# Transformer block with masked cross-attention and a GELU MLP

A Trainium2 kernel in Tile, and a series of changes to it. Each change is traced through the code, then its result is given.

The main loop takes p from 0 to 31, one pass for each half of the queries of 16 head groups (four batches of four groups), and `block` computes scores, softmax and the transposed probabilities that `copies` and `attend` consume. Between these steps `fill` runs queued work: projections of later groups, normalisations, and the MLP products of batch 0 and of the first half of batch 1's hidden units, most of them as seven-product Strassen-Winograd multiplications. The MLP weights stream into slots 8 to 15 of `pbt`; `load_mlp` refills a slot once `count[1]`, the number of product units issued, has passed the last use recorded for the weight in it. `fc_sums` forms weight sums in the two buffers of `wsum` and in half of one weight of each pair, and saves those of batch 0 in `sums_dram`, from which `load_wa` reloads them for the products of `last_mlps`. Semaphores are generated from the order in which the code issues reads and writes of the same bytes, so correctness rests on that order and on the slot numbers.

## The inputs

The reference program's inputs, by name, type and shape:

~~~text
x: float32 [4, 512, 512]
ctx_2048: float32 [4, 512, 512]
mask_BxS2_bf1: bool [4, 512]
L0_xattn_ln1_w: float32 [512]
L0_xattn_ln1_b: float32 [512]
L0_xattn_q_w: float32 [512, 512]
L0_xattn_q_b: float32 [512]
L0_xattn_k_w: float32 [512, 512]
L0_xattn_k_b: float32 [512]
L0_xattn_v_w: float32 [512, 512]
L0_xattn_v_b: float32 [512]
L0_xattn_cproj_w: float32 [512, 512]
L0_xattn_cproj_b: float32 [512]
L0_xattn_ln2_w: float32 [512]
L0_xattn_ln2_b: float32 [512]
L0_xattn_fc_w: float32 [512, 2048]
L0_xattn_fc_b: float32 [2048]
L0_xattn_proj_w: float32 [2048, 512]
L0_xattn_proj_b: float32 [512]
~~~

## The kernel

This version passes the check below. Parts that the changes do not touch are left out, as marked.

~~~python
from contextlib import ExitStack
import numpy as np
import concourse.bass as bass
import concourse.tile as tile
from concourse import mybir
from concourse.bass import ts
from concourse.masks import make_identity
from concourse._compat import with_exitstack
F32 = mybir.dt.float32
U8 = mybir.dt.uint8
AF = mybir.ActivationFunctionType
ALU = mybir.AluOpType
PSUM = bass.MemoryType.PSUM
FMAX = float(np.finfo(np.float32).max)
EPS = 1e-5
P = 128
B, L, D, H = 4, 512, 512, 16
HD = D // H
INNER = 4 * D
NT = L // P
ND = D // P
NG = ND
HG = H // NG
NF = INNER // P
NQ = 4
FQ = NF // NQ
NI = P // HD
NW = B * NG
SPLIT = 1
FIRST = 2
IN_G = (1, 3, 5, 7)
IN_XE = (25, 27, 29, 31)
SINGLE = 10
FOUND1, FOUND5, COPIED = ((0, 0),), ((0, 0), (0, 3)), ((0, 3),)
BY_ROW = ((1, 1), (1, 3))
BY_ACT = ((1, 2),)
NORM_ACT = BY_ACT + ((2, 0), (2, 1))
MW = 8
WARM = 9
PW = 2 * NT * HG * HD
LN1W, LN1B, QB, KB, LN2W, LN2B, FCB = 0, 4, 8, 12, 16, 20, 24
NVEC = 24 + NF
@with_exitstack
def xattn_block(ctx: ExitStack, tc: tile.TileContext, x, rawT, encT, mask, q_w, k_w, v_w, c_w, fc_w, p_w, vecs, rows, out):
    nc = tc.nc
    scale = float(np.float32(1.0) / np.sqrt(HD).astype(np.float32))
    def pools(stack, **bufs):
        return [stack.enter_context(tc.tile_pool(name=n, bufs=k)) for n, k in bufs.items()]
    const, keep, tiles, small = pools(ctx, const=1, keep=1, tiles=4, small=4)
    dram = ctx.enter_context(tc.tile_pool(name="dram", bufs=1, space=bass.MemoryType.DRAM))
    att = ctx.enter_context(ExitStack())
    one, two, five = pools(att, one=1, two=2, five=5)
    banks = [ctx.enter_context(tc.tile_pool(name=n, bufs=4, space=PSUM)) for n in ("ps_acc", "ps_last")]
    ctx.enter_context(tc.manual_schedule())
    ident = const.tile([P, P], F32, tag="ident", name="ident")
    vec = const.tile([P, NVEC], F32, tag="vec", name="vec")
    row = const.tile([P, 3, D], F32, tag="row", name="row")
    m8 = one.tile([P, L], U8, tag="m8", name="m8")
    nhalf = const.tile([P, NT], F32, tag="nhalf", name="nhalf")
    rn, rnT = (const.tile([P, HD], F32, tag=n, name=n) for n in ("rn", "rnT"))
    qb = const.tile([P, NG], F32, tag="qb", name="qb")
    wc = one.tile([P, ND, D], F32, tag="wc", name="wc")
    xe = one.tile([P, NI * (PW + 2 * HD)], F32, tag="xe", name="xe")
    gt = const.tile([P, NI * (PW + 2 * HD)], F32, tag="gt", name="gt")
    eT, xT = (xe[:, i * ND * L : (i + 1) * ND * L].rearrange("p (d l) -> p d l", d=ND) for i in range(2))
    gT = [gt[:, i * FQ * L : (i + 1) * FQ * L].rearrange("p (k l) -> p k l", k=FQ) for i in range(2)]
    pbt = const.tile([P, NF * D], F32, tag="pbt", name="pbt")
    ptt = const.tile([P, 3 * (NF // 2) * (D // 2)], F32, tag="ptt", name="ptt")
    pb = pbt.rearrange("p (c i n) -> p c i n", c=NF // 2, i=2)
    pt = ptt.rearrange("p (s c n) -> p s c n", s=3, c=NF // 2)
    ys = const.tile([P, 3, 2, L // 2], F32, tag="ys", name="ys")
    wsum = const.tile([P, 2, 3, 2, P], F32, tag="wsum", name="wsum")
    hid4 = const.tile([P, NT, D], F32, tag="hid4", name="hid4")
    hid2 = const.tile([P, 2, D], F32, tag="hid2", name="hid2")
    def k_q(w, i):
        n = w % 4 * 2 + i
        return pbt[:, n * D : (n + 1) * D]
    def mlp_w(n):
        n = n % MW + MW
        return pbt[:, n * D : (n + 1) * D]
    def score_tile():
        n = count[2] % 6
        count[2] += 1
        n = n // 2 * 4 + n % 2
        return ptt[:, n * D : (n + 1) * D]
    def score_pair():
        n = (count[2] - 1) % 6 // 2 * 4
        return ptt[:, n * D : (n + 2) * D]
    def kqv_w(w, i):
        n = 4 * i + 2 + (w % 2 if i == 2 or w < SINGLE else 0)
        return ptt[:, n * D : (n + 1) * D].rearrange("p (d f) -> p d f", d=ND)
    S = {"gelu": []}
    count = [0, 0, 0, 0, 0, 0]
    Q = [nc.sync]
    def acc_tile(name):
        n = count[5]
        count[5] += len(banks) > 1
        return banks[n // 4 % len(banks)].tile([P, D], F32, tag="acc", name=name)
    def ln_stat(key, t, src):
        if t == 0:
            S["mv", key] = small.tile([P, NT, 2], F32, tag="mv", name=f"mv{key[0]}_{key[1]}")
        st = small.tile([P, 6], F32, tag="st", name=f"st{key[0]}_{key[1]}_{t}")
        nc.vector.bn_stats(st, src)
        nc.vector.bn_aggr(S["mv", key][:, t, :], st)
    def ln_rs(key):
        ve = small.tile([P, NT], F32, tag="ve", name=f"ve{key[0]}_{key[1]}")
# ... lines 107 to 113 left out
        rs = small.tile([P, NT], F32, tag="rs", name=f"rs{key[0]}_{key[1]}")
        nc.gpsimd.tensor_tensor(rs, ve, nhalf, ALU.pow)
        S["rs", key] = rs
        if key in NORM_ACT:
            nm = small.tile([P, NT], F32, tag="nm", name=f"nm{key[0]}_{key[1]}")
            nc.gpsimd.tensor_tensor(nm, S["mv", key][:, :, 0], rs, ALU.mult)
            nc.gpsimd.tensor_scalar(nm, nm, -1.0, 0.0, ALU.mult, ALU.add)
            S["nm", key] = nm
    def ln_norm(key, t, dst, src):
        if key in NORM_ACT and (key, t) != ((2, 0), 3):
            nc.scalar.activation(
# ... lines 125 to 140 left out
    def queue(b):
        return Q[0] if b else nc.sync
    def load_enc(b):
        for d in range(ND):
            queue(b).dma_start(out=eT[:, d, :], in_=encT[b, ts(d, P), :])
    def load_x(b):
        S["xn", b] = [tiles.tile([P, D], F32, tag="xn", name=f"xn1_{b}_{t}") for t in range(NT)]
        for t in range(NT):
            queue(b).dma_start(out=S["xn", b][t], in_=x[b, ts(t, P), :])
    def ln1(b, part):
        xn = S["xn", b]
        for t in range(NT):
# ... lines 153 to 158 left out
    def load_raw(b):
        S["xn", b] = [tiles.tile([P, L], F32, tag="xn", name=f"raw_{b}_{d}") for d in range(ND)]
        for d in range(ND):
            nc.sync.dma_start(out=S["xn", b][d], in_=rawT[b, ts(d, P), :])
    def store_rn(b):
        nc.vector.transpose(rnT, rn)
        d = S["rn", b] = dram.tile([2, L], F32, tag=f"rn{b}", name=f"rn{b}")
        for i in range(NI):
            nc.sync.dma_start(
                out=d.rearrange("a (t i q) -> i (a t) q", i=NI, q=HD)[i], in_=rnT[i * HD : i * HD + 2 * NT, :]
            )
    def load_rn(b):
        S["rows", b] = [hid2[:, i] for i in range(2)]
        for i in range(2):
            nc.sync.dma_start(out=S["rows", b][i], in_=S["rn", b][i : i + 1, :].broadcast_to([P, L]))
    def ln1_rows(b, *ds):
        for d in ds:
            for i, op in enumerate((ALU.mult, ALU.add)):
                nc.gpsimd.tensor_tensor(S["xn", b][d], S["xn", b][d], S["rows", b][i], op)
    def ln1_affine(b):
        for d in range(ND):
            nc.scalar.activation(
                xT[:, d, :], S["xn", b][d], AF.Identity,
                bias=vec[:, LN1B + d : LN1B + d + 1], scale=vec[:, LN1W + d : LN1W + d + 1],
            )
    def ln1_turn(b, d):
        ln_turn((1, b), d, S["xn", b], xT)
    def load_mask(b, queue):
        queue.dma_start(out=m8, in_=mask[b : b + 1, :].broadcast_to([P, L]))
    def make_mb(b):
        mb = one.tile([P, L], F32, tag="mb", name=f"mb_{b}")
        nc.vector.tensor_scalar(mb, m8, 0.0, FMAX, ALU.is_equal, ALU.mult)
        if b + 1 < B:
            load_mask(b + 1, nc.gpsimd)
        S["mb", b] = mb
    def load_w(w, queue=None, names=("wk", "wq", "wv")):
        if w >= NW:
            return
        g = w % NG
        for i, (n, src) in enumerate((("wk", k_w), ("wq", q_w), ("wv", v_w))):
            if n in names:
                S[n, w] = kqv_w(w, i)
                (queue or Q[0]).dma_start(out=S[n, w], in_=src[:, g, :, :])
    def next_w(w, name):
        if w != SINGLE - 1:
            load_w(w + (2 if w < SINGLE else 1), names=(name,))
    def prep_k(w):
# ... lines 206 to 212 left out
        S["kT", w] = kT
    def prep_q(w):
        b, g = divmod(w, NG)
        qT = k_q(w, 1)
        parts = [slice(0, L)] if w else [slice(0, 2 * P), slice(2 * P, L)]
        for c in parts:
            acc = acc_tile(f"accq_{w}_{c.start}")[:, c]
            for d in range(ND):
                nc.tensor.matmul(acc, S["wq", w][:, d, :], xT[:, d, c], start=(d == 0), stop=(d == ND - 1))
            nc.scalar.activation(qT[:, c], acc, AF.Identity, bias=qb[:, g : g + 1], scale=-scale)
        next_w(w, "wq")
        S["qT", w] = qT
    def prep_v(w):
        b = w // NG
        v = five.tile([P, NT, P], F32, tag="v", name=f"v_{w}")
        acc = acc_tile(f"accv_{w}")
        for t in range(NT):
            for d in range(ND):
                nc.tensor.matmul(
                    acc[:, ts(t, P)], eT[:, d, ts(t, P)], S["wv", w][:, d, :],
                    start=(d == 0), stop=(d == ND - 1),
                )
        load_w(w + 2, names=("wv",))
        nc.scalar.copy(v, acc.rearrange("p (t f) -> p t f", t=NT))
        S["v", w] = v
        if w:
            v_bias(w)
    held_back = []
    def run_(fn):
        fn()
    def prep_v_pair(w, later=False):
        pair = range(w, w + 2)
        for u in pair:
            S["v", u] = five.tile([P, NT, P], F32, tag="v", name=f"v_{u}")
# ... lines 247 to 260 left out
    def v_bias(w):
        v, bias = S["v", w], row[:, 2, ts(w % NG, P)]
        nc.gpsimd.tensor_tensor(v, v, bias[:, None, :].broadcast_to([P, NT, P]), ALU.add)
    def scores(w, qt):
        qT, kT = S["qT", w], S["kT", w]
        S["sc", w, qt] = [acc_tile(f"sc_{w}_{qt}_{h}") for h in range(HG)]
        for h in range(HG):
            r = slice(h * HD, (h + 1) * HD)
            nc.tensor.matmul(S["sc", w, qt][h], qT[r, ts(qt, P)], kT[r, :], start=True, stop=True)
    def soften(w, qt, *heads):
        for h in heads:
            s = score_tile()
            mn = small.tile([P, 1], F32, tag="mn", bufs=2 * HG, name=f"mn_{w}_{qt}_{h}")
# ... lines 274 to 280 left out
    def turn(w, qt, k):
        tb = S["tb", w, qt // 2]
        tv = tb[:, :, :PW].rearrange("p j (a t h q) -> p a h t j q", a=2, t=NT, h=HG)
        nc.vector.transpose(tv[:, qt % 2, 2 * k : 2 * k + 2], S["ps", w, qt, k])
    def block(w, half, fill, pairs, mid):
        q0, q1 = 2 * half, 2 * half + 1
        if half == 0:
            S["sums", w] = small.tile([P, NT, HG], F32, tag="sums", name=f"sums_{w}")
        tb = S["tb", w, half] = two.tile([P, NI, PW + 2 * HD], F32, tag="tb", name=f"tb_{w}_{half}")
# ... lines 290 to 299 left out
        rs = small.tile([P, 2, HG], F32, tag="rsum", name=f"rsum_{w}_{half}")
        nc.vector.reciprocal(rs, S["sums", w][:, 2 * half : 2 * half + 2, :])
        rr = one.tile([P, 2, HG, HD], F32, tag="rr", name=f"rr_{w}_{half}")
        nc.scalar.copy(rr, rs[:, :, :, None].broadcast_to([P, 2, HG, HD]))
        if not pairs:
            gelus()
# ... lines 306 to 308 left out
        )
        waiting.append((w, half))
        last = w == NW - 1 and half
        if last:
            exchange()
        fill(1)
        if not last:
            exchange()
        fill(2)
    waiting, held = [], {}
    def target(w, half):
        pair = 2 * w + half
        return "gt" if pair in IN_G else "xe" if pair in IN_XE else "pT"
    def exchange():
        while waiting and target(*waiting[0]) not in held:
            w, half = waiting.pop(0)
            held[target(w, half)] = w, half
            copies(w, half)
    def copies(w, half):
        tb, to = S["tb", w, half], target(w, half)
        if to == "pT":
            pT = one.tile([P, NI, PW + 2 * HD], F32, tag="pT", name=f"pT_{w}_{half}")
        else:
            pT = (gt if to == "gt" else xe).rearrange("p (i n) -> p i n", i=NI)
        for i in range(NI):
            nc.gpsimd.tensor_copy(pT[ts(i, HD), i], tb[ts(i, HD), i])
        for d in range(1, NI):
            for i in (0, 2, 1, 3):
                j = (i + d) % NI
                nc.sync.dma_start(out=pT[ts(j, HD), i], in_=tb[ts(i, HD), j])
        S["pT", w, half] = pT
    def attend(w, half):
        b, g = divmod(w, NG)
        if g == 0 and half == 0:
            S["oT", b] = one.tile([P, NG, L], F32, tag="oT", name=f"oT_{b}")
        v, pT = S["v", w], S["pT", w, half]
        av = acc_tile(f"av_{w}_{half}")
        o = S["oT", b][:, g, ts(half, 2 * P)]
        shape, kw = "p (a i q) -> p a i q", dict(a=2, i=NI)
        pv = pT[:, :, :PW].rearrange("p i (a t h q) -> p t h a i q", a=2, t=NT, h=HG)
        p = [[pv[:, t, h] for h in range(HG)] for t in range(NT)]
        r = pT[:, :, PW:].rearrange("p i (a q) -> p a i q", a=2)
        for t in range(NT):
            for h in range(HG):
                nc.tensor.matmul(
                    av[ts(h, HD), : 2 * P].rearrange(shape, **kw), v[:, t, ts(h, HD)], p[t][h],
                    start=(t == 0), stop=(t == NT - 1),
                )
        o, a = o.rearrange(shape, **kw), av[:, : 2 * P].rearrange(shape, **kw)
        nc.vector.tensor_tensor(o, a, r, ALU.mult)
        del held[target(w, half)]
        exchange()
    def add_row(h, i):
        nc.gpsimd.tensor_tensor(h, h, row[:, i, :], ALU.add)
    def stays(b, t):
        return b == 0 or b == SPLIT and t < 2
    def load_h(b, *ts_):
        if ("xa", b) not in S:
            S["xa", b] = dram.tile([L, D], F32, tag=f"xa{b}", name=f"xa{b}")
        for t in ts_:
            if b == B - 1:
                S["h", b, t] = k_q(t // 2, t % 2)
            else:
                S["h", b, t] = (
                    (hid2 if b else hid4)[:, t] if stays(b, t)
                    else tiles.tile([P, D], F32, tag="xn", name=f"h_{b}_{t}")
# ... lines 375 to 378 left out
    def c_bias(b):
        for t in range(NT):
            add_row(S["h", b, t], 0)
# ... lines 382 to 389 left out
    def cproj_last():
        b = B - 1
        wt, ot = (two.tile([P, NI, PW + 2 * HD], F32, tag="tb", name=n) for n in ("wct", "oTt"))
# ... lines 393 to 402 left out
        def product(n, x, w):
            q[n] = acc_half(f"q{n}c")
            for t in range(2):
                for k in range(2):
                    nc.tensor.matmul(q[n][:, t], x[:, k, ts(t, P)], w[:, k], start=(k == 0), stop=(k == 1))
        def join(engine, i, j, src):
            o = h[:, 2 * i : 2 * i + 2, ts(j, HL)]
            add(engine, o, src, o)
        def store(t):
            nc.sync.dma_start(out=S["xa", b][ts(t, P), :], in_=S["h", b, t])
        def one():
            b_sums(w11, w12, w21, w22, t1, t2, t3, t4)
            sub(s3, a11, a21)
        def two_():
            product(1, a11, w11)
            nc.scalar.copy(p1, q[1])
            product(2, a12, w21)
        def three():
            product(7, s3, t3)
        def sums():
            sub(s2, a22, s3)
            sub(s4, a12, s2)
            add(nc.vector, s1, s2, a11)
# ... lines 426 to 447 left out
    def load_xn(b):
        for t in range(NT):
            S["h", b, t] = tiles.tile([P, D], F32, tag="xn", name=f"hn_{b}_{t}")
            Q[0].dma_start(out=S["h", b, t], in_=S["xa", b][ts(t, P), :])
    def load_hid(b, ts_):
        for t in ts_:
            if ("hid", b, t) not in S:
                S["hid", b, t] = hid4[:, t]
            Q[0].dma_start(out=S["hid", b, t], in_=S["xa", b][ts(t, P), :])
        for t in ts_:
            add_row(S["hid", b, t], 1)
    def stat2(b, t):
        ln_stat((2, b), t, S["h", b, t])
    def norm2(b, t):
        h = S["h", b, t]
        y = tiles.tile([P, D], F32, tag="xn", name=f"xn2_{b}_{t}") if stays(b, t) else h
        S.setdefault(("yn", b), {})[t] = y
        ln_norm((2, b), t, y, h)
    def proj_bias(b):
        for t in range(NT):
            if stays(b, t):
                add_row(S["hid", b, t], 1)
    def ln2_turn(b, d):
        if d == 0:
            S["yT", b] = keep.tile([P, ND, L], F32, tag="yT", name=f"yT_{b}")
        ln_turn((2, b), d, S["yn", b], S["yT", b])
    def fcs(b, *cs):
        return [("fc", b, c) for c in cs]
    def pjs(b, q, *parts):
        return [("p", b, q, n) for n in parts or range(NT if b else 3)]
    products = fcs(0, 0, 1, 2, 3) + pjs(0, 0) + fcs(0, 4, 5) + pjs(0, 1) + fcs(0, 6, 7) + pjs(0, 2)
    products += fcs(SPLIT, 0) + pjs(0, 3, 0) + fcs(SPLIT, 1) + pjs(0, 3, 1, 2) + fcs(SPLIT, 2)
    products += fcs(SPLIT, 3) + pjs(SPLIT, 0) + pjs(SPLIT, 1)
    last_use, done = {}, 0
    for name, b, i, *_ in products:
        n = 2 if name == "fc" else FQ
        done += 2 if name == "fc" else 1
        n = range(i * n, (i + 1) * n)
        if (name, b) == ("p", 0) and _[0] == 2:
            n = n[2:]
        last_use |= {(name, b, f): done - 1 for f in n}
    weights = [(*k, n) for k, n in last_use.items()]
    weights += [("p", SPLIT, FIRST * FQ + k, None) for k in range(MW)]
    def load_mlp():
        while count[0] < len(weights) and (count[0] < MW or weights[count[0] - MW][3] < count[1]):
            name, b, f, _ = weights[count[0]]
            w = mlp_w(count[0])
            if name == "fc":
                w = w.rearrange("p (d f) -> p d f", d=ND)
            Q[0].dma_start(out=w, in_=fc_w[:, f, :, :] if name == "fc" else p_w[ts(f, P), :])
            S[name + "w", b, f] = w if name == "fc" else count[0] % MW + MW
            count[0] += 1
    NP = NF // 2
    HL = L // 2
    def sub(o, x0, x1, engine=None):
        (engine or nc.vector).tensor_tensor(o, x0, x1, ALU.subtract)
    def add(engine, o, x0, x1):
        engine.tensor_tensor(o, x0, x1, ALU.add)
    def a_sums(a11, a12, a21, a22, s1, s2, s3, s4, engine=None):
        add(engine or nc.vector, s1, a21, a22)
        sub(s3, a11, a21, engine)
        sub(s2, s1, a11, engine)
        sub(s4, a12, s2, engine)
    def b_sums(b11, b12, b21, b22, t1, t2, t3, t4):
        sub(t1, b12, b11)
        sub(t2, b22, t1)
        sub(t3, b22, b12)
        sub(t4, b21, t2)
    def y_blocks(b):
        return [S["yT", b][:, 2 * k : 2 * k + 2, j * HL : (j + 1) * HL] for k in range(2) for j in range(2)]
    def y_sums(b):
        y11, y12, y21, y22 = y_blocks(b)
        e = nc.gpsimd if b == SPLIT else nc.vector
        sub(ys[:, 0], y12, y11)
        sub(ys[:, 1], y22, ys[:, 0])
        sub(y12, y22, y12, e)
        sub(ys[:, 2], y21, ys[:, 1], e)
    def acc_half(name):
        return acc_tile(name).rearrange("p (i l) -> p i l", i=2)
    def gelus(q=None):
        for item in list(S["gelu"]):
            if q in (None, item[0]):
                S["gelu"].remove(item)
                item[1]()
    def fc_seven(b, c, g, a, s, half, q=None):
        y11, t3, y21, y22 = y_blocks(b)
        t1, t2, t4 = (ys[:, i] for i in range(3))
        s1, s2, s3, s4 = s
        q1, q26 = (acc_half(f"{n}_{b}_{c}") for n in ("q1", "q26"))
        q57, q34 = (half(f"{n}_{b}_{c}") for n in ("q57", "q34"))
        p1 = small.tile([P, HL], F32, tag="p1", bufs=1, name=f"p1_{b}_{c}")
        g = g.rearrange("p i (j l) -> p (i j) l", j=2)
        def product(o, x, y):
            for k in range(2):
                nc.tensor.matmul(o, x[:, k], y[:, k], start=(k == 0), stop=(k == 1))
        product(q1[:, 0], a[0][:, 0:2], y11)
        nc.scalar.copy(p1, q1[:, 0])
        gelus()
        product(q26[:, 0], a[0][:, 2:4], y21)
        product(q26[:, 1], s2, t2)
        add(nc.vector, g[:, 0:4:3], q26, p1[:, None, :].broadcast_to([P, 2, HL]))
        product(q57[:, 1], s3, t3)
        product(q57[:, 0], s1, t1)
        u2 = g[:, 3:4]
        add(nc.vector, g[:, 1:3], q57, u2.broadcast_to([P, 2, HL]))
        add(nc.vector, g[:, 3], q57[:, 0], g[:, 2])
        product(q34[:, 0], s4, y22)
        product(q34[:, 1], a[1][:, 2:4], t4)
        add(nc.vector, g[:, 1:3], q34, g[:, 1:3])
        def gelu():
            for i in range(2):
                f = 2 * c + i
                h = g[:, 2 * i : 2 * i + 2]
                nc.scalar.activation(h, h, AF.Gelu_apprx_tanh, bias=vec[:, FCB + f : FCB + f + 1], scale=1.0)
        S["gelu"].append((q, gelu))
        if q is None:
            gelus()
    sums_dram = dram.tile([NP, P, 4, 2, P], F32, tag="ws", name="ws")
    fc_pairs = [(0, c) for c in range(NP)] + [(SPLIT, c) for c in range(FIRST * FQ // 2)]
    def raw_pair(b, c):
        return [S["fcw", b, 2 * c + i] for i in range(2)]
    def fc_sums(ahead=2):
        while count[3] < len(fc_pairs) and count[3] < count[4] + ahead:
            b, c = fc_pairs[count[3]]
            if ("fcw", b, 2 * c + 1) not in S:
                return
            x, y = raw_pair(b, c)
            s = wsum[:, count[3] % 2]
            a_sums(x[:, :2], x[:, 2:], y[:, :2], y[:, 2:], s[:, 0], s[:, 1], y[:, :2], s[:, 2], nc.gpsimd)
            if b == 0:
                nc.gpsimd.dma_start(out=sums_dram[c, :, :3], in_=s)
                nc.gpsimd.dma_start(out=sums_dram[c, :, 3], in_=y[:, :2])
            S["ws", b, c] = s[:, 0], s[:, 1], y[:, :2], s[:, 2]
            count[3] += 1
    def fc_by_pair(b, c):
        q, k = divmod(2 * c, FQ)
        fc_seven(b, c, gT[q % 2][:, k : k + 2, :], raw_pair(b, c), S["ws", b, c], acc_half, q % 2)
        count[1] += 2
        count[4] += 1
        load_mlp()
    def proj_blocks(b, q):
        g = gT[q % 2]
        w = [pbt[:, n * D : (n + 2) * D].rearrange("p (k f) -> p k f", k=2) for n in
             (S.get(("pw", b, q * FQ + k), MW) for k in (0, 2))]
        a11, a21, a12, a22 = (g[:, 2 * k : 2 * k + 2, ts(i, HL)] for k in range(2) for i in range(2))
        w11, w12, w21, w22 = (w[k][:, :, ts(j, HL)] for k in range(2) for j in range(2))
        x, y = (
            ptt[:, n * D : (n + 1) * D].rearrange("p (k l) -> p k l", k=2)
            for n in ((10, 11) if (b, q) == (0, NQ - 1) else (3, 7))
        )
        return a11, a21, a12, a22, w11, w12, w21, w22, x, y
    def proj_sums(b, q, sides):
        a11, a21, a12, a22, w11, w12, w21, w22, x, y = proj_blocks(b, q)
        if "a" in sides:
            gelus(q % 2)
# ... lines 603 to 606 left out
            sub(a21, a11, a21, nc.gpsimd)
        if "w" in sides:
            sub(w12, w22, w12, nc.gpsimd)
    def proj_whole(b, q, t):
        gelus(q % 2)
        acc = acc_tile(f"accp_{b}_{q}_{t}")
        for k in range(FQ):
            n = S["pw", b, q * FQ + k]
            nc.tensor.matmul(
                acc, gT[q % 2][:, k, ts(t, P)], pbt[:, n * D : (n + 1) * D], start=(k == 0), stop=(k == FQ - 1)
            )
        h = S["hid", b, t]
        nc.vector.tensor_tensor(h, acc, h, ALU.add)
        count[1] += 1
        load_mlp()
    def proj(b, q, part):
        if b:
            proj_whole(b, q, part)
            return
        a11, a21, a12, a22, w11, w12, w21, w22, x, y = proj_blocks(b, q)
        def product(name, a, w):
            o = acc_half(f"{name}_{b}_{q}")
            for t in range(2):
                for k in range(2):
                    nc.tensor.matmul(o[:, t], a[:, k, ts(t, P)], w[:, k], start=(k == 0), stop=(k == 1))
            return o
        def join(engine, i, j, src):
            h = hid4[:, 2 * i : 2 * i + 2, ts(j, HL)]
            add(engine, h, src, h)
        if part == 0:
            q1 = product("q1j", a11, w11)
# ... lines 638 to 646 left out
            else:
                nc.scalar.copy(a11, q5)
            q2 = product("q2j", a12, w21)
            join(nc.vector, 0, 0, q2)
            sub(a12, a12, x, nc.gpsimd)
            sub(w21, w21, y, nc.gpsimd)
        elif part == 1:
            q7 = product("q7j", a21, w12)
            q6 = product("q6j", x, y)
            add(nc.vector, y, q6, w11)
            add(nc.vector, x, q7, y)
            late = () if (b, q) in FOUND1 else ((0, 0, w11),)
            if (b, q) not in FOUND5:
                late += (0, 1, a11), (1, 1, a11)
            for i, j, src in late:
                join(nc.gpsimd, i, j, src)
        else:
            q3 = product("q3j", a12, w22)
            late = (1, 1, x), (0, 1, y), (1, 0, x)
            if (b, q) in COPIED:
                nc.scalar.copy(w22, q3)
                late += (0, 1, w22), (1, 0, w21)
            else:
                join(nc.vector, 0, 1, q3)
            q4 = product("q4j", a22, w21)
            if (b, q) in COPIED:
                nc.scalar.copy(w21, q4)
            else:
                join(nc.vector, 1, 0, q4)
            for i, j, src in late:
                join(nc.gpsimd, i, j, src)
            if q == NQ - 1:
                for t in range(NT):
                    nc.gpsimd.dma_start(out=out[b, ts(t, P), :], in_=S["hid", b, t])
        count[1] += 1
        load_mlp()
    wa = [gt[:, i * 2048 : i * 2048 + 1024].rearrange("p (i d f) -> p i d f", i=2, d=ND) for i in range(2)]
    ws = [gt[:, i * 2048 + 1024 : i * 2048 + 2048].rearrange("p (i k f) -> p i k f", i=4, k=2) for i in range(2)]
    def load_wa(c):
        nc.sync.dma_start(out=wa[c % 2][:, 0], in_=fc_w[:, 2 * c, :, :])
        nc.sync.dma_start(out=wa[c % 2][:, 1, 2:], in_=fc_w[:, 2 * c + 1, 2:, :])
        nc.sync.dma_start(out=ws[c % 2], in_=sums_dram[c])
    def p_sums(c):
        c = slice(c, c + 2)
        b11, b12, b21, b22 = (pb[:, c, k, j * HL : (j + 1) * HL] for k in range(2) for j in range(2))
        b_sums(b11, b12, b21, b22, pt[:, 0, c], pt[:, 1, c], b12, pt[:, 2, c])
    def last_mlps():
        last, = pools(ctx, last=1)
        ps_last = banks.pop()
        count[5] = 0
        ga = last.tile([P, NP, 2, L], F32, tag="ga", name="ga")
        gs = last.tile([P, 3, NP, HL], F32, tag="gs", name="gs")
        hl = last.tile([P, NT, D], F32, tag="hl", name="hl")
        for t in range(NT):
            S["hid", SPLIT + 1, t] = hl[:, t]
        p1p, u2p, u3p = (last.tile([P, 2, HL], F32, tag=n, name=n) for n in ("p1p", "u2p", "u3p"))
        p1s = last.tile([P, 2, P], F32, tag="p1s", name="p1s")
        tt = last.tile([P, 4, 3, NP // 2, P], F32, tag="tt", name="tt")
# ... lines 705 to 708 left out
        def more(i):
            if i == 5:
                return S["more"]
            return [w_more[:, 4 * n : 4 * n + 4] if i == 4 else tt[:, i, n] for n in range(3)]
        def quarters(m):
            return [m[:, i * NP // 2 : (i + 1) * NP // 2, ts(j, P)] for i in range(2) for j in range(2)]
        def w_sums(i, w):
            w11, w12, w21, w22 = quarters(w)
            t1, t2, t4 = more(i)
            return [lambda o=o, x=x, y=y: sub(o, x, y) for o, x, y in (
                (t1, w12, w11), (t2, w22, t1), (w12, w22, w12), (t4, w21, t2)
            )]
        def x_sums(x, free):
            x11, x21, x12, x22 = quarters(x)
            s1, s2, s4 = free if isinstance(free, list) else quarters(free)[:3]
            add(nc.vector, s1, x21, x22)
            sub(s2, s1, x11)
            sub(x21, x11, x21)
            sub(s4, x12, s2, nc.gpsimd)
        def forty_nine(b, name, o, x, w, free, i, parts=None):
            x11, s3, x12, x22 = quarters(x)
            s1, s2, s4 = free if isinstance(free, list) else quarters(free)[:3]
            w11, t3, w21, w22 = quarters(w)
            t1, t2, t4 = more(i)
            r1, r26 = (acc_tile(f"{n}{name}_{b}").rearrange("p (i n) -> p i n", i=4) for n in ("r1", "r26"))
            r57, r34 = (
                half_tile(f"{n}{name}_{b}").rearrange("p i (j n) -> p (i j) n", j=2) for n in ("r57", "r34")
            )
            o = o.rearrange("p t (j n) -> p (t j) n", j=2)
            p1 = p1s[:, i % 2]
            def product(r, x, w):
                for c in range(NP // 2):
                    nc.tensor.matmul(r, x[:, c], w[:, c], start=(c == 0), stop=(c == NP // 2 - 1))
            product(r1[:, 0], x11, w11)
            nc.scalar.copy(p1, r1[:, 0])
            product(r26[:, 0], x12, w21)
            product(r26[:, 1], s2, t2)
            add(nc.vector, o[:, 0:4:3], r26[:, :2], p1[:, None, :].broadcast_to([P, 2, P]))
            product(r57[:, 1], s3, t3)
            product(r57[:, 0], s1, t1)
            add(nc.vector, o[:, 1:3], r57[:, :2], o[:, 3:4].broadcast_to([P, 2, P]))
            add(nc.vector, o[:, 3], r57[:, 0], o[:, 2])
            if parts:
                for n, h in enumerate(parts):
                    add(nc.vector, h, o[:, n], h)
            product(r34[:, 0], s4, w22)
            product(r34[:, 1], x22, t4)
            if parts:
                for n in (1, 2):
                    add(nc.vector, parts[n], r34[:, n - 1], parts[n])
                return
            add(nc.vector, o[:, 1:3], r34[:, :2], o[:, 1:3])
        def half_tile(name):
            return ps_last.tile([P, D], F32, tag="acc", name=name).rearrange("p (i l) -> p i l", i=2)
        def g_sums(c):
            c = slice(c, c + 2)
            a11, a12, a21, a22 = (ga[:, c, k, j * HL : (j + 1) * HL] for j in range(2) for k in range(2))
            a_sums(a11, a12, a21, a22, gs[:, 0, c], gs[:, 1, c], a21, gs[:, 2, c])
        def fc_pair(b, c):
            fc_seven(b, c, ga[:, c], [wa[c % 2][:, i] for i in range(2)],
                     [ws[c % 2][:, i] for i in (0, 1, 3, 2)], half_tile)
        def project(b, pairs, sums, turns, middle):
            g11, g12, g21, g22 = (ga[:, :, k, j * HL : (j + 1) * HL] for j in range(2) for k in range(2))
            b11, b12, b21, b22 = (pb[:, :, k, j * HL : (j + 1) * HL] for k in range(2) for j in range(2))
            t1, t2, t3, t4 = pt[:, 0], pt[:, 1], b12, pt[:, 2]
            s1, s2, s3, s4 = gs[:, 0], gs[:, 1], g21, gs[:, 2]
            def product(o, a, w, ts_=range(2)):
                for t in ts_:
                    for c in pairs:
                        nc.tensor.matmul(
                            o[:, t], a[:, c, ts(t, P)], w[:, c], start=(c == pairs[0]), stop=(c == pairs[-1])
                        )
            def hid(i, j, t):
                return S["hid", b, 2 * i + t][:, j * HL : (j + 1) * HL]
            def join(engine, i, j, src):
                for t in range(2):
                    add(engine, hid(i, j, t), src[:, t], hid(i, j, t))
            def store(i, j):
                for t in range(2):
                    nc.sync.dma_start(out=out[b, ts(2 * i + t, P), j * HL : (j + 1) * HL], in_=hid(i, j, t))
# ... lines 789 to 825 left out
            else:
# ... lines 827 to 835 left out
                product(q6, s2, t2)
                add(nc.vector, u2p, q6, p1p)
                join(nc.vector, 0, 1, q3)
                q7 = half_tile(f"q7p_{b}")
                product(q7, s3, t3)
                add(nc.vector, u3p, q7, u2p)
                for i, j, src in ((0, 1, u2p), (1, 0, u3p), (1, 1, u3p)):
                    join(nc.gpsimd, i, j, src)
                q5 = half_tile(f"q5p_{b}")
                product(q5, s1, t1)
                join(nc.vector, 0, 1, q5)
                join(nc.vector, 1, 1, q5)
            store(0, 1)
            store(1, 1)
            if b > SPLIT:
                parts = [hid(1, 0, t)[:, ts(j, P)] for t in range(2) for j in range(2)]
                middle()
                forty_nine(b, "4", u2p, g22, t4, s3, 5, parts)
                for t in range(2):
                    nc.sync.dma_start(out=out[b, ts(2 + t, P), :HL], in_=hid(1, 0, t))
                return
            middle()
            q4 = half_tile(f"q4p_{b}"), acc_half(f"q4p_{b}")
            for t in range(2):
                product(q4[t], g22, t4, (t,))
                add(nc.vector, hid(1, 0, t), q4[t][:, t], hid(1, 0, t))
                nc.sync.dma_start(out=out[b, ts(2 + t, P), :HL], in_=hid(1, 0, t))
        half = FIRST * FQ // 2
        to_split = (
            w_sums(4, pb[:, :, 1, :HL]) + w_sums(0, pb[:, :, 1, HL:]) + w_sums(1, pt[:, 1])
            + w_sums(2, pb[:, :, 0, HL:]) + w_sums(3, pt[:, 0])
        )
        def split(n):
            for _ in range(min(n, len(to_split))):
                to_split.pop(0)()
        for b, pairs, new in (
            (SPLIT, range(half, NP), range(half)), (SPLIT + 1, range(NP), ()), (SPLIT + 2, range(NP), ())
        ):
            for c in pairs:
# ... lines 875 to 897 left out
            def sums(b=b, new=new):
                for c in new[::2]:
                    p_sums(c)
                if new:
                    load_hid(b + 1, range(NT))
            def turns(b=b):
                if b + 1 < B:
                    run(turns2(b + 1))
                if b == SPLIT:
                    load_xn(B - 1)
            def middle(b=b):
                if b + 1 < B:
                    y_sums(b + 1)
# ... lines 911 to 916 left out
    CHAIN, TURN = 3.4, 0.5
    def do(fn):
        return [(0.0, fn)]
    def next_(fn):
        return [(0.01, fn)]
    def A(w):
        if w >= NW:
            return []
        return [
            (CHAIN, lambda: prep_k(w)),
            (CHAIN, lambda: prep_q(w)),
            (CHAIN, lambda: prep_v(w)),
        ]
    def V(w, later=False):
        return [(CHAIN, lambda: prep_v_pair(w, later))]
    def C(b):
        return [(CHAIN, lambda t=t: cproj(b, t)) for t in range(NT)]
    def turns1(b):
        return [(TURN, lambda d=d: ln1_turn(b, d)) for d in range(ND)]
    def turns2(b):
        return [(TURN, lambda d=d: ln2_turn(b, d)) for d in range(ND)]
    def inputs(b):
        ln = [(0.0, lambda part=part: ln1(b, part)) for part in range(3)]
        return do(lambda: load_x(b)), ln, turns1(b), do(lambda: load_enc(b))
    def run(work, budget=None):
        spent = 0.0
        while work and (budget is None or spent + work[0][0] / 2 <= budget):
            cost, fn = work.pop(0)
            fn()
            spent += cost
        return spent
# ... lines 948 to 984 left out
    ]
    def some(n):
        taken = []
        while n > 0:
            n -= 1 if mlp[0][0] == CHAIN else 2
            taken.append(mlp.pop(0))
        assert n == 0
        return taken
    def pre(b, q, sides="aw"):
        return do(lambda: proj_sums(b, q, sides))
    def hid_(b, *ts_):
        return do(lambda: load_hid(b, ts_))
    def h_(b, *ts_):
        return do(lambda: load_h(b, *ts_))
    def cb(b):
        return do(lambda: c_bias(b))
    def pb_(b):
        return do(lambda: proj_bias(b))
    def rs(b):
        return do(lambda: ln_rs((2, b)))
    def stat(b, *ts_):
        return do(lambda: [stat2(b, t) for t in ts_])
    def norm(b, *ts_):
        return do(lambda: [norm2(b, t) for t in ts_])
    ahead, mids, fills = {}, {}, {}
    def put(p, *work, before=(), mid=()):
        work = [item for part in work for item in part]
        ahead[p], mids[p] = list(before), list(mid)
        fills[p] = work
    k2, q2, v2 = A(2)
    k3, q3, v3 = A(3)
    k4, q4, v4 = A(4)
    k5, q5, v5 = A(5)
    k6, q6, v6 = A(6)
    put(0, [(CHAIN, lambda: prep_v(1)), v2], do(lambda: (load_raw(1), store_rn(1))), [k2])
    put(1, [k3, (0.0, lambda: prep_q(1)), (CHAIN, lambda: (prep_v(3), load_enc(1), load_rn(1)))])
    put(2, [q2], [k4], do(lambda: ln1_rows(1, 0, 1)))
    put(3, [q3], do(lambda: ln1_rows(1, 2, 3)), [v4])
    put(4, [k5, v5], do(lambda: ln1_affine(1)))
    put(5, [q4, q5])
    put(6, [k6, q6])
    x1, x2, x3, x4 = inputs(2)
    k, q, v = A(7)
    c, t2 = C(0), turns2(0)
    put(7, [v6, k], cb(0))
    put(8, x1, [q, v], x4)
    put(9, c[:1], do(lambda: attend(3, 1)), x2[:2], c[1:2], x2[2:], stat(0, 0), c[2:3], stat(0, 1),
        c[3:], stat(0, 2), x3, stat(0, 3), rs(0))
    k, q, v = A(8)
    put(10, [k], norm(0, 0, 1), [v], norm(0, 2, 3), do(fc_sums), [q], t2)
    k, q, v = A(9)
    put(11, [k, v], some(2), pb_(0), mid=do(lambda: y_sums(0)))
    x1, x2, x3, x4 = inputs(3)
    put(12, [q], some(2))
    k, q, v = A(10)
    put(13, [k], some(2))
    put(14, [q], some(2), x1, pre(0, 0))
    put(15, some(1), x2[:1], V(10, True), x2[1:2], do(lambda: load_raw(3)), some(2), do(lambda: (store_rn(3), load_rn(3))))
    k, q, v = A(11)
    put(16, do(lambda: ln1_rows(3, *range(ND))), [k, q], some(2), h_(1, 0, 1))
    put(17, next_(lambda: ln1_affine(3)), h_(1, 2, 3), x4, cb(1), C(1))
    k, q, v = A(12)
    put(18, [q], some(2), pre(0, 1))
    k12 = k
    k, q, v = A(13)
    put(19, [k12], some(1), [q], stat(1, 0, 1))
    put(20, [k], some(2))
    put(21, V(12), stat(1, 2, 3), rs(1), some(2))
    k, q, v = A(14)
    t2 = turns2(1)
    put(22, [k, q], norm(1, 0, 1), some(2), norm(1, 2, 3), pre(0, 2))
    k15, q15, _ = A(15)
    put(23, some(1), [k15], t2, pb_(1), h_(2, 2, 3, 0, 1))
    c = C(2)
    put(24, [q15], cb(2), V(14), do(lambda: y_sums(SPLIT)))
    put(25, c[:3], pre(0, 3, "a"), some(1))
    put(26, c[3:], do(lambda: attend(12, 0)), pre(0, 3, "w"), some(1))
    put(27, some(3))
    put(28, some(3))
    put(29, some(3))
    put(30, some(3), mid=hid_(1, 2, 3))
    put(31, some(3))
    due = {p: (p - 2,) for p in range(10, 2 * NW)}
    due |= {p: (p - 3,) for p in range(3, 9)} | {9: (6,), 26: ()}
    for p in range(2 * NW):
        w, half = divmod(p, 2)
        if half == 0 and w and w % NG == 0:
            make_mb(w // NG)
        run(ahead[p])
        for pair in due.get(p, ()):
            attend(*divmod(pair, 2))
        if p > 10:
            fc_sums(1 if p == 29 else 2)
        while held_back:
            held_back.pop(0)()
        def fill(n, work=fills[p]):
            if n or not work or work[0][0] <= CHAIN:
                run(work, CHAIN if n < 2 else None)
        block(w, half, fill, any(cost > CHAIN for cost, _ in fills[p]), mids[p])
    gelus()
    first_c = FIRST * FQ // 2
    load_h(B - 1, *range(NT))
    run(stat(2, 0, 1))
    attend(NW - 1, 0)
    c = cproj_last()
    c[0]()
    run(some(2) + do(c[1]) + stat(2, 2, 3) + rs(2) + cb(B - 1) + norm(2, 0, 1) + some(1) + do(c[2]))
    load_wa(first_c)
    attend(NW - 1, 1)
# ... lines 1094 to 1103 left out
def kernel(**inputs):
# ... lines 1105 to 1107 left out
    def chunks(v):
        return v.reshape(-1, P).T
    def by_partition(w):
        return np.ascontiguousarray(w.reshape(-1, P, w.shape[1]).transpose(1, 0, 2))
    def by_chunk(w):
        return np.ascontiguousarray(w.reshape(-1, P, w.shape[1] // P, P).transpose(1, 2, 0, 3))
# ... lines 1114 to 1131 left out
    args = [
        nc.dram_tensor(n, v.shape, mybir.dt.from_np(v.dtype), kind="ExternalInput").ap() for n, v in arrays.items()
    ]
    args.append(nc.dram_tensor("out_dram", (B, L, D), F32, kind="ExternalOutput").ap())
# ... lines 1136 to 1140 left out
~~~

## The check

Each version is built for the chip and then run in the instruction-level simulator with its race detector on. The run must end, and the outputs must be finite and agree with the reference within bounds. A version can fail by a data race (a PSUM bank conflict among them), a semaphore race, a deadlock, NaN or inf, wrong values, a read of memory that it has not written, or a refusal by the build. The simulator fills memory that was never written with NaN and refuses most reads of bytes that still belong to an earlier tile. Tile gives a tile its slot at its first write; tiles of one tag take their slots in the order in which the code first writes them, while other ready work may be reordered; a deadlock over slots is found when the kernel is built.

## Change 1, to the kernel above

~~~diff
--- before.py
+++ after.py
@@ -76,8 +76,7 @@
         n = w % 4 * 2 + i
         return pbt[:, n * D : (n + 1) * D]
     def mlp_w(n):
-        n = n % MW + MW
-        return pbt[:, n * D : (n + 1) * D]
+        return pbt[:, (n + MW) * D : (n + MW + 1) * D]
     def score_tile():
         n = count[2] % 6
         count[2] += 1
@@ -89,7 +88,7 @@
     def kqv_w(w, i):
         n = 4 * i + 2 + (w % 2 if i == 2 or w < SINGLE else 0)
         return ptt[:, n * D : (n + 1) * D].rearrange("p (d f) -> p d f", d=ND)
-    S = {"gelu": []}
+    S = {"gelu": [], "late": []}
     count = [0, 0, 0, 0, 0, 0]
     Q = [nc.sync]
     def acc_tile(name):
@@ -315,7 +314,7 @@
         if not last:
             exchange()
         fill(2)
-    waiting, held = [], {}
+    waiting, held, between = [], {}, {}
     def target(w, half):
         pair = 2 * w + half
         return "gt" if pair in IN_G else "xe" if pair in IN_XE else "pT"
@@ -336,6 +335,8 @@
             for i in (0, 2, 1, 3):
                 j = (i + d) % NI
                 nc.sync.dma_start(out=pT[ts(j, HD), i], in_=tb[ts(i, HD), j])
+            if d == 1:
+                between.pop((w, half), lambda: None)()
         S["pT", w, half] = pT
     def attend(w, half):
         b, g = divmod(w, NG)
@@ -486,16 +487,22 @@
         if (name, b) == ("p", 0) and _[0] == 2:
             n = n[2:]
         last_use |= {(name, b, f): done - 1 for f in n}
-    weights = [(*k, n) for k, n in last_use.items()]
-    weights += [("p", SPLIT, FIRST * FQ + k, None) for k in range(MW)]
-    def load_mlp():
-        while count[0] < len(weights) and (count[0] < MW or weights[count[0] - MW][3] < count[1]):
-            name, b, f, _ = weights[count[0]]
-            w = mlp_w(count[0])
+    weights = [(*k, n, i % MW) for i, (k, n) in enumerate(last_use.items())]
+    weights += [("p", SPLIT, FIRST * FQ + k, None, (len(weights) + k) % MW) for k in range(MW)]
+    n = next(i for i, w in enumerate(weights) if w[:2] == ("p", SPLIT))
+    weights[n : n + FQ] = weights[n + 2 : n + FQ] + weights[n : n + 2]
+    free = [
+        next((o[3] for o in reversed(weights[:i]) if o[4] == w[4]), -1) for i, w in enumerate(weights)
+    ]
+    def load_mlp(most=len(weights)):
+        end = min(count[0] + most, len(weights))
+        while count[0] < end and free[count[0]] < count[1]:
+            name, b, f, _, n = weights[count[0]]
+            w = mlp_w(n)
             if name == "fc":
                 w = w.rearrange("p (d f) -> p d f", d=ND)
             Q[0].dma_start(out=w, in_=fc_w[:, f, :, :] if name == "fc" else p_w[ts(f, P), :])
-            S[name + "w", b, f] = w if name == "fc" else count[0] % MW + MW
+            S[name + "w", b, f] = w if name == "fc" else n + MW
             count[0] += 1
     NP = NF // 2
     HL = L // 2
@@ -584,7 +591,8 @@
         fc_seven(b, c, gT[q % 2][:, k : k + 2, :], raw_pair(b, c), S["ws", b, c], acc_half, q % 2)
         count[1] += 2
         count[4] += 1
-        load_mlp()
+        if (b, c) != (SPLIT, 2):
+            load_mlp()
     def proj_blocks(b, q):
         g = gT[q % 2]
         w = [pbt[:, n * D : (n + 2) * D].rearrange("p (k f) -> p k f", k=2) for n in
@@ -610,10 +618,11 @@
     def proj_whole(b, q, t):
         gelus(q % 2)
         acc = acc_tile(f"accp_{b}_{q}_{t}")
-        for k in range(FQ):
+        for i in range(FQ):
+            k = (i + FQ // 2) % FQ
             n = S["pw", b, q * FQ + k]
             nc.tensor.matmul(
-                acc, gT[q % 2][:, k, ts(t, P)], pbt[:, n * D : (n + 1) * D], start=(k == 0), stop=(k == FQ - 1)
+                acc, gT[q % 2][:, k, ts(t, P)], pbt[:, n * D : (n + 1) * D], start=(i == 0), stop=(i == FQ - 1)
             )
         h = S["hid", b, t]
         nc.vector.tensor_tensor(h, acc, h, ALU.add)
@@ -662,24 +671,26 @@
                 join(nc.gpsimd, i, j, src)
         else:
             q3 = product("q3j", a12, w22)
-            late = (1, 1, x), (0, 1, y), (1, 0, x)
-            if (b, q) in COPIED:
+            copied = (b, q) in COPIED
+            if copied:
                 nc.scalar.copy(w22, q3)
-                late += (0, 1, w22), (1, 0, w21)
             else:
                 join(nc.vector, 0, 1, q3)
             q4 = product("q4j", a22, w21)
-            if (b, q) in COPIED:
+            if copied:
                 nc.scalar.copy(w21, q4)
             else:
                 join(nc.vector, 1, 0, q4)
-            for i, j, src in late:
+            for i, j, src in (1, 1, x), (0, 1, y), (1, 0, x):
                 join(nc.gpsimd, i, j, src)
-            if q == NQ - 1:
-                for t in range(NT):
-                    nc.gpsimd.dma_start(out=out[b, ts(t, P), :], in_=S["hid", b, t])
+            if copied:
+                S["late"].append(lambda: (join(nc.gpsimd, 0, 1, w22), join(nc.gpsimd, 1, 0, w21)))
         count[1] += 1
-        load_mlp()
+        if (q, part) != (NQ - 1, 2):
+            load_mlp()
+    def store_out(b):
+        for t in range(NT):
+            nc.sync.dma_start(out=out[b, ts(t, P), :], in_=S["hid", b, t])
     wa = [gt[:, i * 2048 : i * 2048 + 1024].rearrange("p (i d f) -> p i d f", i=2, d=ND) for i in range(2)]
     ws = [gt[:, i * 2048 + 1024 : i * 2048 + 2048].rearrange("p (i k f) -> p i k f", i=4, k=2) for i in range(2)]
     def load_wa(c):
@@ -1017,9 +1028,9 @@
     k5, q5, v5 = A(5)
     k6, q6, v6 = A(6)
     put(0, [(CHAIN, lambda: prep_v(1)), v2], do(lambda: (load_raw(1), store_rn(1))), [k2])
-    put(1, [k3, (0.0, lambda: prep_q(1)), (CHAIN, lambda: (prep_v(3), load_enc(1), load_rn(1)))])
-    put(2, [q2], [k4], do(lambda: ln1_rows(1, 0, 1)))
-    put(3, [q3], do(lambda: ln1_rows(1, 2, 3)), [v4])
+    put(1, [k3, (0.0, lambda: prep_q(1)), (CHAIN, lambda: (prep_v(3), load_enc(1)))], next_(lambda: load_rn(1)))
+    put(2, [q2], [q3], do(lambda: ln1_rows(1, 0, 1)))
+    put(3, [k4], do(lambda: ln1_rows(1, 2, 3)), [v4])
     put(4, [k5, v5], do(lambda: ln1_affine(1)))
     put(5, [q4, q5])
     put(6, [k6, q6])
@@ -1061,7 +1072,8 @@
     put(26, c[3:], do(lambda: attend(12, 0)), pre(0, 3, "w"), some(1))
     put(27, some(3))
     put(28, some(3))
-    put(29, some(3))
+    put(29, some(1), do(lambda: (fc_sums(), S["late"].pop()())), some(2), do(lambda: (store_out(0), load_mlp())))
+    between[14, 1] = lambda: load_mlp(2)
     put(30, some(3), mid=hid_(1, 2, 3))
     put(31, some(3))
     due = {p: (p - 2,) for p in range(10, 2 * NW)}
~~~

The change reorders the last weight loads and the matmuls of proj_whole, postpones the joins of w22 and w21, and moves store_out, load_rn and some load_mlp calls. Two things are to be checked: whether the slots that load_mlp(2) refills from between[14, 1] exclude those the postponed joins still read, and whether free gives the last use of each slot's previous weight.

In `put(29`, `some(1)` issues the last part of `proj` for (0, 3), unit 32 of `products`; the next item calls `S["late"].pop()()`. After unit 31 entries 0 to 41 are loaded, since `free[42]` is 31, and unit 32 skips its `load_mlp`. So `load_mlp(2)` loads entries 42 and 43 into slots 0 and 1, the slots of `w21` and `w22`. Pair (14, 1) enters `waiting` just before `fill(1)`. Unless they ran earlier, `fill(1)` runs the part (3.4) and the zero-cost joins (3.4 + 0 fits the budget) before `exchange()` reaches `copies`. The joins are thus issued before the refill, and the refill waits for their reads.

Entries 40 to 43 become weights 2, 3, 0, 1 of `SPLIT` and keep their slots. The search on `o[4] == w[4]` finds entries 34 and 35 (29) for 40 and 41, 32 and 33 (31) for 42 and 43, 36 to 39 (33, 33, 35, 35) for 44 to 47. `None` stands only in entries 48 to 55, the final holders.

`store_out(0)` follows the joins and precedes `hid_(1, 2, 3)`, which refills `hid4`. In `proj_whole`, `start` and `stop` follow `i`, so they still mark the first and the last matmul. In the early passes `k4` still follows `load_enc(1)`, `q3` still precedes `ln1_affine(1)`, which rewrites `xT`, and `load_rn(1)` still precedes `ln1_rows`.

Verdict: it passes the check.

Result: the version passed the check.

## Change 2, on top of change 1

~~~diff
--- before.py
+++ after.py
@@ -582,10 +582,15 @@
             s = wsum[:, count[3] % 2]
             a_sums(x[:, :2], x[:, 2:], y[:, :2], y[:, 2:], s[:, 0], s[:, 1], y[:, :2], s[:, 2], nc.gpsimd)
             if b == 0:
-                nc.gpsimd.dma_start(out=sums_dram[c, :, :3], in_=s)
-                nc.gpsimd.dma_start(out=sums_dram[c, :, 3], in_=y[:, :2])
+                S["late"].append(lambda c=c, s=s, y=y: (
+                    nc.gpsimd.dma_start(out=sums_dram[c, :, :3], in_=s),
+                    nc.gpsimd.dma_start(out=sums_dram[c, :, 3], in_=y[:, :2]),
+                ))
             S["ws", b, c] = s[:, 0], s[:, 1], y[:, :2], s[:, 2]
             count[3] += 1
+    def late():
+        while S["late"]:
+            S["late"].pop(0)()
     def fc_by_pair(b, c):
         q, k = divmod(2 * c, FQ)
         fc_seven(b, c, gT[q % 2][:, k : k + 2, :], raw_pair(b, c), S["ws", b, c], acc_half, q % 2)
@@ -736,7 +741,7 @@
             sub(s2, s1, x11)
             sub(x21, x11, x21)
             sub(s4, x12, s2, nc.gpsimd)
-        def forty_nine(b, name, o, x, w, free, i, parts=None):
+        def forty_nine(b, name, o, x, w, free, i, parts=None, ready=None):
             x11, s3, x12, x22 = quarters(x)
             s1, s2, s4 = free if isinstance(free, list) else quarters(free)[:3]
             w11, t3, w21, w22 = quarters(w)
@@ -760,14 +765,20 @@
             add(nc.vector, o[:, 1:3], r57[:, :2], o[:, 3:4].broadcast_to([P, 2, P]))
             add(nc.vector, o[:, 3], r57[:, 0], o[:, 2])
             if parts:
-                for n, h in enumerate(parts):
-                    add(nc.vector, h, o[:, n], h)
+                r4 = half_tile(f"r4{name}_{b}").rearrange("p i (j n) -> p (i j) n", j=2)
+                for n in (0, 1):
+                    add(nc.vector, parts[n], o[:, n], parts[n])
+                product(r34[:, 0], s4, w22)
+                add(nc.vector, parts[1], r34[:, 0], parts[1])
+                ready(0)
+                for n in (2, 3):
+                    add(nc.vector, parts[n], o[:, n], parts[n])
+                product(r4[:, 0], x22, t4)
+                add(nc.vector, parts[2], r4[:, 0], parts[2])
+                ready(1)
+                return
             product(r34[:, 0], s4, w22)
             product(r34[:, 1], x22, t4)
-            if parts:
-                for n in (1, 2):
-                    add(nc.vector, parts[n], r34[:, n - 1], parts[n])
-                return
             add(nc.vector, o[:, 1:3], r34[:, :2], o[:, 1:3])
         def half_tile(name):
             return ps_last.tile([P, D], F32, tag="acc", name=name).rearrange("p (i l) -> p i l", i=2)
@@ -861,9 +872,10 @@
             if b > SPLIT:
                 parts = [hid(1, 0, t)[:, ts(j, P)] for t in range(2) for j in range(2)]
                 middle()
-                forty_nine(b, "4", u2p, g22, t4, s3, 5, parts)
-                for t in range(2):
-                    nc.sync.dma_start(out=out[b, ts(2 + t, P), :HL], in_=hid(1, 0, t))
+                forty_nine(
+                    b, "4", u2p, g22, t4, s3, 5, parts,
+                    lambda t: nc.sync.dma_start(out=out[b, ts(2 + t, P), :HL], in_=hid(1, 0, t)),
+                )
                 return
             middle()
             q4 = half_tile(f"q4p_{b}"), acc_half(f"q4p_{b}")
@@ -1049,7 +1061,7 @@
     put(12, [q], some(2))
     k, q, v = A(10)
     put(13, [k], some(2))
-    put(14, [q], some(2), x1, pre(0, 0))
+    put(14, [q], some(2), x1, pre(0, 0), do(late))
     put(15, some(1), x2[:1], V(10, True), x2[1:2], do(lambda: load_raw(3)), some(2), do(lambda: (store_rn(3), load_rn(3))))
     k, q, v = A(11)
     put(16, do(lambda: ln1_rows(3, *range(ND))), [k, q], some(2), h_(1, 0, 1))
@@ -1072,7 +1084,7 @@
     put(26, c[3:], do(lambda: attend(12, 0)), pre(0, 3, "w"), some(1))
     put(27, some(3))
     put(28, some(3))
-    put(29, some(1), do(lambda: (fc_sums(), S["late"].pop()())), some(2), do(lambda: (store_out(0), load_mlp())))
+    put(29, some(1), do(lambda: (fc_sums(), late())), some(2), do(lambda: (store_out(0), load_mlp())))
     between[14, 1] = lambda: load_mlp(2)
     put(30, some(3), mid=hid_(1, 2, 3))
     put(31, some(3))
@@ -1087,6 +1099,8 @@
             attend(*divmod(pair, 2))
         if p > 10:
             fc_sums(1 if p == 29 else 2)
+            if p != 14:
+                late()
         while held_back:
             held_back.pop(0)()
         def fill(n, work=fills[p]):
~~~

The change postpones the sums_dram writes to calls of late() and splits the last product of forty_nine so that each half is stored when ready. Two things are to be checked: whether wsum and y keep each pair's sums until late() issues their DMAs, and whether every addition into parts precedes the ready call that stores that part.

Each lambda binds `c=c, s=s, y=y`. `wsum` has two buffers chosen by `count[3] % 2`, so pair j + 2 overwrites pair j and needs `count[4]` at j + 1; `y` is a weight slot refilled only after its pair's `fc_by_pair`. With `count[4]` at 0, `put(10` sums only pairs 0 and 1, and the `late()` of p = 11 comes before `block`, hence before the first `fc_by_pair`. Later passes call `late()` right after `fc_sums`, except p = 14, where pair 4 is summed and `do(late)` ends the work list. Only pair 3 is multiplied in between: `count[4]` becomes 4 while pair 6 needs 5, and `y` (weight 9, last use 12) stays while `count[1]` is 8.

`parts` runs over t, then j, so `ready(0)` stores `parts[0]` and `parts[1]`. Both have received `o`, and `parts[1]` also `r34[:, 0]`. Before `ready(1)`, `parts[2]` and `parts[3]` receive `o`, and `parts[2]` receives `r4[:, 0]` from a PSUM tile of its own. All six additions are issued ahead of the store that reads them.

Verdict: it passes the check.

Result: the version passed the check.

## Change 3, on top of change 2

~~~diff
--- before.py
+++ after.py
@@ -582,7 +582,7 @@
             s = wsum[:, count[3] % 2]
             a_sums(x[:, :2], x[:, 2:], y[:, :2], y[:, 2:], s[:, 0], s[:, 1], y[:, :2], s[:, 2], nc.gpsimd)
             if b == 0:
-                S["late"].append(lambda c=c, s=s, y=y: (
+                S["late"].append(lambda: (
                     nc.gpsimd.dma_start(out=sums_dram[c, :, :3], in_=s),
                     nc.gpsimd.dma_start(out=sums_dram[c, :, 3], in_=y[:, :2]),
                 ))
~~~

The change removes the default arguments c, s and y from the lambda that fc_sums appends to S["late"]. Two things are to be checked: whether each postponed lambda, when late() calls it, writes its own pair's s and y to that pair's sums_dram[c], and whether wsum and y still hold those sums at that time.

`fc_sums` rebinds `c`, `s` and `y` in every trip of its `while` loop, and the lambda reads these variables when it is called. `load_mlp` loads entries 0 to 7 in one call, since their `free` is -1, so the first `fc_sums` that finds pair 0's weights finds pair 1's as well. With `count[4]` at 0 and `ahead=2` it makes two trips, appends two lambdas and stops at 2 < 2 with `c` = 1 and `s` = `wsum[:, 1]`. When `late()` calls them, both write pair 1's sums to `sums_dram[1]`. No DMA writes `sums_dram[0]`. Pairs 2 to 7 are summed one per call, each call with its own variables, and reach their own slices.

The buffers themselves last long enough: pair 0's sums stay in `wsum[:, 0]` until pair 2 is summed at p = 12, after the `late()` of p = 11. No lambda names them any more, though.

`load_wa` fills `ws[c % 2]` from `sums_dram[c]`, and for batch 2 `pairs` is `range(NP)`, beginning with c = 0. That slice was never written, so every element loaded is NaN.

Verdict: it produces NaN or inf.

Result: the version produced NaN or inf.

~~~text
NonfiniteError: ws_103 has 131072 nan elements, 100%
~~~

## Change 4, on top of change 1

~~~diff
--- before.py
+++ after.py
@@ -502,7 +502,7 @@
             if name == "fc":
                 w = w.rearrange("p (d f) -> p d f", d=ND)
             Q[0].dma_start(out=w, in_=fc_w[:, f, :, :] if name == "fc" else p_w[ts(f, P), :])
-            S[name + "w", b, f] = w if name == "fc" else n + MW
+            S[name + "w", b, f] = w if name == "fc" else count[0] % MW + MW
             count[0] += 1
     NP = NF // 2
     HL = L // 2
@@ -591,8 +591,7 @@
         fc_seven(b, c, gT[q % 2][:, k : k + 2, :], raw_pair(b, c), S["ws", b, c], acc_half, q % 2)
         count[1] += 2
         count[4] += 1
-        if (b, c) != (SPLIT, 2):
-            load_mlp()
+        load_mlp()
     def proj_blocks(b, q):
         g = gT[q % 2]
         w = [pbt[:, n * D : (n + 2) * D].rearrange("p (k f) -> p k f", k=2) for n in
~~~

The change records projection slots in S from count[0] instead of n, and calls load_mlp after every fc_by_pair. Two things are to be checked: whether S["pw"] names the slot of pbt that the DMA of that weight filled, and whether load_mlp after the pair (SPLIT, 2) leaves w21 and w22 intact until the postponed joins have read them.

`mlp_w(n)` directs the DMA of an entry to slot n + 8 of `pbt`, where n is the entry's stored slot. For entries 0 to 39 that slot is the index modulo 8, so `count[0] % MW + MW` names the same place. Entries 40 to 43 are weights 2, 3, 0, 1 of `SPLIT` with slots 2, 3, 0, 1: their DMAs fill 10, 11, 8, 9, while `S["pw"]` records 8, 9, 10, 11. `proj_whole(1, 0, t)` thus takes slot 10 for k = 0, which holds weight 2, and slot 8 for k = 2, which holds weight 0; k = 1 and 3 are exchanged likewise. From entry 44 on the numbers agree again.

After pair (`SPLIT`, 2) `count[1]` is 34, and `load_mlp` may refill slots 0 and 1, those of `w22` and `w21`. In `put(29` the item with `S["late"].pop()()` stands before the `some(2)` that issues this pair, so the joins have been issued first. This place holds.

All weights are loaded and finite, but chunks meet the wrong weights for all four t, and these sums go into `S["hid", 1, t]`: batch 1 comes out wrong.

Verdict: it gives wrong values.

Result: the version gave wrong values.

~~~text
output 0 (4, 512, 512): relative error 8.191e-02 (under 2e-2 is asked for); farthest at (1, 155, 356): -0.739887535572052 for 0.06322017312049866
~~~

## Change 5, on top of change 1

~~~diff
--- before.py
+++ after.py
@@ -618,11 +618,10 @@
     def proj_whole(b, q, t):
         gelus(q % 2)
         acc = acc_tile(f"accp_{b}_{q}_{t}")
-        for i in range(FQ):
-            k = (i + FQ // 2) % FQ
+        for k in range(FQ):
             n = S["pw", b, q * FQ + k]
             nc.tensor.matmul(
-                acc, gT[q % 2][:, k, ts(t, P)], pbt[:, n * D : (n + 1) * D], start=(i == 0), stop=(i == FQ - 1)
+                acc, gT[q % 2][:, k, ts(t, P)], pbt[:, n * D : (n + 1) * D], start=(k == 0), stop=(k == FQ - 1)
             )
         h = S["hid", b, t]
         nc.vector.tensor_tensor(h, acc, h, ALU.add)
~~~

The change makes proj_whole take its four products in the order k = 0 to 3 again, with start and stop tied to k. Two things are to be checked: whether all four S["pw"] weights are loaded before proj_whole issues its matmuls, and whether start falls on the first and stop on the last matmul issued into acc.

`products` ends with `fcs(SPLIT, 2)`, `fcs(SPLIT, 3)` and the parts of `proj_whole`. Weights 2 and 3 (entries 40 and 41, `free` 29) are loaded when `count[1]` is 31. Weights 0 and 1 (entries 42 and 43, `free` 31) are loaded by `between[14, 1]` during p = 29, after unit 32. The first `proj_whole` is unit 37, issued in `put(30`, so k = 0 finds its weight. For q = 1, entries 44 and 45 (33) come with the `load_mlp()` that closes `put(29` at 34, entries 46 and 47 (35) after pair (`SPLIT`, 3) at 36; q = 1 starts with unit 41. Every DMA is issued before its matmul, which waits for it.

The loop issues k = 0, 1, 2, 3, so `start=(k == 0)` falls on the first and `stop=(k == FQ - 1)` on the last. `acc` is 512 fp32 values per partition, one whole bank. By the Trainium skill, page "PSUM — Partial Sum Buffer", the first matmul of a group clears the bank's written bits and overwrites; the other three then add, and `nc.vector.tensor_tensor` reads all four products.

Verdict: it passes the check.

Result: the version passed the check.

## Change 6, to the kernel above

~~~diff
--- before.py
+++ after.py
@@ -610,10 +610,11 @@
     def proj_whole(b, q, t):
         gelus(q % 2)
         acc = acc_tile(f"accp_{b}_{q}_{t}")
-        for k in range(FQ):
+        for i in range(FQ):
+            k = (i + FQ // 2) % FQ
             n = S["pw", b, q * FQ + k]
             nc.tensor.matmul(
-                acc, gT[q % 2][:, k, ts(t, P)], pbt[:, n * D : (n + 1) * D], start=(k == 0), stop=(k == FQ - 1)
+                acc, gT[q % 2][:, k, ts(t, P)], pbt[:, n * D : (n + 1) * D], start=(i == 0), stop=(i == FQ - 1)
             )
         h = S["hid", b, t]
         nc.vector.tensor_tensor(h, acc, h, ALU.add)
~~~

The change makes proj_whole issue its four matmuls in the order k = 2, 3, 0, 1, with start and stop tied to i. Two things are to be checked: whether start falls on the first and stop on the last matmul issued into acc, and whether each k occurs once and pairs its slice of gT with its own S["pw"] slot.

With `FQ` = 4, `k = (i + FQ // 2) % FQ` gives k = 2, 3, 0, 1 for i = 0 to 3. `start=(i == 0)` sits on k = 2, the first matmul issued into `acc`, and `stop=(i == FQ - 1)` on k = 1, the last. `acc` holds 512 fp32 values per partition, one whole bank, and is a new tile for each (b, q, t). The Trainium skill, page "PSUM — Partial Sum Buffer", states that the group's first matmul clears the written bits and overwrites, and later ones accumulate where the bit is set. So k = 2 replaces old contents and 3, 0, 1 add.

The four values of k are distinct, and both operands use k after it is computed: `gT[q % 2][:, k, ts(t, P)]` and `n = S["pw", b, q * FQ + k]`. For q = 0 entries 40 to 43 are recorded as `count[0] % MW + MW` = 8 to 11, the slices `mlp_w` filled; for q = 1 entries 44 to 47 are 12 to 15. Entries 40 to 43 are loaded after unit 32 and entries 44 to 47 by the end of unit 36, and the first `proj_whole` is unit 37, so any order finds its weights. Only the fp32 order of addition differs.

Verdict: it passes the check.

Result: the version passed the check.
